# A change to a kernel

A Trainium2 kernel in raw Bass. Each change is traced through the code before it is run; then its result is given, and at the end why.

## The inputs

The reference program's inputs, by name, type and shape:

~~~text
x: float32 [64, 128, 256]
adj: int32 [64, 128, 128]
L0_gnn_attn_w: float32 [3, 512]
L0_gnn_attn_b: float32 [3]
L0_gnn_W1: float32 [3, 256, 1024]
L0_gnn_b1: float32 [3, 1024]
L0_gnn_W2: float32 [3, 1024, 256]
L0_gnn_b2: float32 [3, 256]
L0_gnn_g1: float32 [3, 256]
L0_gnn_beta1: float32 [3, 256]
L0_gnn_g2: float32 [3, 256]
L0_gnn_beta2: float32 [3, 256]
L1_gnn_W: float32 [256, 256]
L1_gnn_a: float32 [512, 1]
L2_gnn_weights: float32 [2, 256, 256]
L2_gnn_bias: float32 [16, 256]
L3_gnn_W: float32 [256, 256]
L3_gnn_b: float32 [256]
L3_gnn_attn: float32 [256, 256]
~~~

## The kernel

This version passes the check below. Parts that the changes do not touch are left out, as marked.

~~~python
import concourse.bass as bass
from concourse import mybir
from contextlib import ExitStack
F32, F16, BF16, I32 = mybir.dt.float32, mybir.dt.float16, mybir.dt.bfloat16, mybir.dt.int32
ALU, ACT, AX = mybir.AluOpType, mybir.ActivationFunctionType, mybir.AxisListType
B, N, D = 64, 128, 256
G = 4
NG = B // G
T = G * N
L = 3
KD = D // 128
H = 4 * D
KH = H // 128
STEPS = L * NG
EPS = 1e-5
SLOPE = 0.2
FAR = 9e15
WS = 64.0
HB = 3
def first_network(nc, xs, ident, half, bank, x, adj, attn_w, attn_b, w1, b1_down, w2, b2, g1, beta1, g2, beta2, g1_down, beta1_down):
    ctx = ExitStack()
    with ctx:
        def sb(name, shape, dt=F32):
            return ctx.enter_context(nc.sbuf_tensor(name, shape, dt))
        def sem(name):
            return ctx.enter_context(nc.semaphore(name))
        mask = sb("mask", [128, NG, G, N], BF16)
        w1h = sb("w1h", [128, L, KD, H], F16)
        w1l = sb("w1l", [128, L, KD, H], F16)
        w2h = sb("w2h", [128, L, KH, D], F16)
        w2l = sb("w2l", [128, L, KH, D], F16)
# ... lines 32 to 37 left out
        b1c = sb("b1c", [128, L, KH])
        g1c = sb("g1c", [128, L, KD])
        beta1c = sb("beta1c", [128, L, KD])
        gt = sb("gt", [128, 2, KH, T], F16)
        stage = gt[:, :, :, :].rearrange("p a k t -> p (a k t)").bitcast(F32)
        ht = sb("ht", [128, 2, KD, T], F16)
        htf = sb("htf", [128, KD, T])
        g32 = sb("g32", [128, HB, T])
        z = sb("z", [128, G, D])
        z2 = sb("z2", [128, G, D])
        hb = sb("hb", [128, 2, G, D])
        v = sb("v", [128, G, N])
        pts = sb("pts", [128, G, N])
# ... lines 51 to 67 left out
        ff = bank[3:5]
        agg = bank[5:7]
        sp = bank[7]
        def pair(banks, g):
            return banks[g // 2][:, (g % 2) * D:(g % 2 + 1) * D]
        par_in = sem("par_in")
        w_in = [sem(f"w_in{i}") for i in range(2)]
        x_in = [sem(f"x_in{i}") for i in range(2)]
        adj_in = [sem(f"adj_in{i}") for i in range(2)]
        adj_used = sem("adj_used")
        w_used = sem("w_used")
        w_split = sem("w_split")
        const_ready = sem("const_ready")
        init_chain = sem("init_chain")
        x_ready = sem("x_ready")
# ... lines 83 to 88 left out
        pt_ready = sem("pt_ready")
        pt_copied = sem("pt_copied")
# ... lines 91 to 96 left out
        hth_done = sem("hth_done")
        htl_done = sem("htl_done")
        hb_chain = sem("hb_chain")
        hb_ready = sem("hb_ready")
# ... lines 101 to 104 left out
        ff_ready = sem("ff_ready")
        ln2_chain = sem("ln2_chain")
        var2_ready = sem("var2_ready")
        rstd2_ready = sem("rstd2_ready")
        z2_ready = sem("z2_ready")
        x_chain = sem("x_chain")
        x_stored = sem("x_stored")
        block = ctx.enter_context(nc.Block())
        @block.sync
        def _(eng):
            def load_w(l):
                eng.dma_start(stage[:, 0:2048].rearrange("p (k h) -> p k h", k=KD),
                              w1[l].rearrange("(k p) h -> p k h", p=128)).then_inc(w_in[0], 16)
                eng.dma_start(stage[:, 2048:4096].rearrange("p (k d) -> p k d", k=KH),
                              w2[l].rearrange("(k p) d -> p k d", p=128)).then_inc(w_in[1], 16)
            def load_adj(g, b):
                eng.dma_start(adji[:, b, :, :], adj[g].rearrange("g i j -> i g j")).then_inc(adj_in[b], 16)
            def load_x(g, b):
                eng.dma_start(xs[:, g, :, :], x[g].rearrange("g n d -> n g d")).then_inc(x_in[b], 16)
            load_w(0)
            load_adj(0, 0)
            load_adj(1, 1)
            load_x(0, 0)
            load_x(1, 1)
            for g in range(2, NG):
                eng.wait_ge(adj_used, g - 1)
                load_adj(g, g % 2)
            for l in range(1, L):
                eng.wait_ge(w_used, 2 * l)
                eng.wait_ge(w_split, 2 * l)
                load_w(l)
            for g in range(NG):
                eng.wait_ge(x_in[g % 2], 16 * (g // 2 + 1))
                eng.sem_inc(x_ready, 1)
                if g + 2 < NG:
                    load_x(g + 2, g % 2)
            with eng.Fori(NG, STEPS) as s:
                eng.wait_ge(x_stored, s - (NG - 1))
                eng.sem_inc(x_ready, 1)
        @block.gpsimd
        def _(eng):
# ... lines 146 to 150 left out
            for tile, src in ((aw, attn_w), (g1b, g1), (betab, beta1), (junk_b2, b2), (g2b, g2), (beta2b, beta2)):
                eng.dma_start(tile[:, :, :], src.partition_broadcast(128)).then_inc(par_in, 16)
            eng.dma_start(ab[:, :], attn_b.partition_broadcast(128)).then_inc(par_in, 16)
            for tile, src in ((b1c, b1_down), (g1c, g1_down), (beta1c, beta1_down)):
                eng.dma_start(tile[:, :, :], src).then_inc(par_in, 16)
            eng.wait_ge(par_in, 16 * 10)
            eng.tensor_tensor(out=betab[:, :, :], in0=betab[:, :, :], in1=junk_b2[:, :, :], op=ALU.add)\
               .then_inc(hb_chain, 1)
            def wide(t, l):
                return t[:, l, :].unsqueeze(1).to_broadcast([128, G, D])
            def root(var_ready, rstd_ready, ve, rstd, s):
                eng.wait_ge(var_ready, s + 1)
                eng.tensor_tensor(out=rstd[:, :], in0=ve[:, :], in1=half[:, :], op=ALU.pow).then_inc(rstd_ready, 1)
            def gain1(s, l):
# ... lines 165 to 168 left out
                eng.tensor_tensor(out=hb[:, s & 1, :, :], in0=hb[:, s & 1, :, :], in1=wide(betab, l), op=ALU.add)\
                   .then_inc(hb_ready, 1)
            def gain2(s, slot, l):
                eng.wait_ge(z2_ready, s + 1)
                eng.tensor_tensor(out=xs[:, slot, :, :], in0=z2[:, :, :], in1=wide(g2b, l), op=ALU.mult)\
                   .then_inc(x_chain, 1)
                eng.wait_ge(x_chain, s + 1)
                eng.tensor_tensor(out=xs[:, slot, :, :], in0=xs[:, slot, :, :], in1=wide(beta2b, l), op=ALU.add)\
                   .then_inc(x_stored, 1)
            root(var1_ready, rstd1_ready, ve1, rstd1, 0)
            gain1(0, 0)
            def step(t, first=False, last=False):
                if not first:
                    u = t - 1
                    root(var2_ready, rstd2_ready, ve2, rstd2, u)
                    gain2(u, u & (NG - 1), layer(u))
                if not last:
                    s = t + 1
                    root(var1_ready, rstd1_ready, ve1, rstd1, s)
                    gain1(s, layer(s))
# ... lines 189 to 193 left out
            gain2(STEPS - 1, NG - 1, L - 1)
        @block.scalar
        def _(eng):
            for l in range(L):
                for i, dst in enumerate((w1h, w2h)):
                    eng.wait_ge(w_in[i], 16 * (l + 1))
                    eng.activation(dst[:, l, :, :].rearrange("p k h -> p (k h)"), stage[:, 2048 * i:2048 * (i + 1)],
                                   ACT.Copy, scale=WS).then_inc(w_used, 1)
            def exps(s):
                eng.wait_ge(scores_ready, s + 1)
                for g in range(G):
                    ins = eng.activation(v[:, g, :], v[:, g, :], ACT.Exp, bias=nm[:, g:g + 1],
                                         accum_out=rs[:, g:g + 1])
                ins.then_inc(exp_done, 1)
            def heads(s, l):
                for k in range(KD):
                    eng.wait_ge(ht_ready, KD * s + k + 1)
                    sc, bi = g1c[:, l, k:k + 1], beta1c[:, l, k:k + 1]
                    eng.activation(ht[:, 0, k, :], agg[k][:, :], ACT.Identity, scale=sc, bias=bi)
                    eng.activation(htf[:, k, :], agg[k][:, :], ACT.Identity, scale=sc, bias=bi).then_inc(hth_done, 1)
            def gelus(t, l, first=False):
                if not first:
                    eng.wait_ge(ff_ready, G * t)
                for m in range(KH):
                    eng.wait_ge(hid_ready, KH * t + m + 1)
                    if not (first and m < HB):
                        eng.wait_ge(gl_done, KH * t + reuse(m))
                    eng.activation(g32[:, m % HB, :], hid[m % HB][:, :], ACT.Gelu, scale=1.0 / WS,
                                   bias=b1c[:, l, m:m + 1]).then_inc(gelu_done, 1)
                    eng.wait_ge(gelu_done, KH * t + m + 1)
                    eng.activation(gt[:, 0, m, :], g32[:, m % HB, :], ACT.Copy).then_inc(gh_done, 1)
            eng.wait_ge(par_in, 16 * 10)
            exps(0)
            heads(0, 0)
            exps(1)
            gelus(0, 0, first=True)
            exps(2)
            heads(1, 0)
            with eng.Fori(1, STEPS - 2) as t:
                gelus(t, layer(t))
                exps(t + 2)
                heads(t + 1, layer(t + 1))
            gelus(STEPS - 2, L - 1)
            heads(STEPS - 1, L - 1)
            gelus(STEPS - 1, L - 1)
        @block.tensor
        def _(eng):
            def spread(s):
                eng.wait_ge(cols_done, 2 * G * (s + 1))
                for g in range(G):
                    ins = eng.matmul(sp[:, g * N:(g + 1) * N], sij[:, G + g:G + g + 1].to_broadcast([128, 128]),
                                     ident[:, :], start=True, stop=True)
                ins.then_inc(spread_ready, 1)
            def turn(s):
                eng.wait_ge(exp_done, s + 1)
                for g in range(G):
                    ins = eng.transpose(sp[:, g * N:(g + 1) * N], v[:, g, :], ident[:, :])
                ins.then_inc(pt_ready, 1)
            def gather(s, slot, first=False):
                eng.wait_ge(pt_copied, s + 1)
                eng.wait_ge(x_ready, s + 1)
                if not first:
                    eng.wait_ge(hth_done, KD * s)
                for g in range(G):
                    eng.matmul(pair(agg, g), pts[:, g, :], xs[:, slot, g, :], start=True, stop=True)\
                       .then_inc(agg_ready, 1)
            def heads(s):
                eng.wait_ge(z_ready, s + 1)
                for k in range(KD):
                    for g in range(G):
                        ins = eng.transpose(agg[k][:, g * N:(g + 1) * N], z[:, g, k * 128:(k + 1) * 128], ident[:, :])
                    ins.then_inc(ht_ready, 1)
            def up(t, l, first=False):
                for m in range(KH):
                    if m == 0:
                        eng.wait_ge(hth_done, KD * (t + 1))
                        eng.wait_ge(htl_done, KD * (t + 1))
                    if not (first and m < HB):
                        eng.wait_ge(gelu_done, KH * t + reuse(m))
                    n = 0
                    for k in range(KD):
                        for w, a in ((w1h, 0), (w1h, 1), (w1l, 0)):
                            ins = eng.matmul(hid[m % HB][:, :], w[:, l, k, m * 128:(m + 1) * 128], ht[:, a, k, :],
                                             start=(n == 0), stop=(n == 3 * KD - 1))
                            n += 1
                    ins.then_inc(hid_ready, 1)
            def down(t, l, g, first=False):
                if g == 0 and not first:
                    eng.wait_ge(z2_ready, t)
                for k in range(KH):
                    eng.wait_ge(gh_done, KH * t + k + 1) if g == 0 else None
                    eng.wait_ge(gl_done, KH * t + k + 1) if g == 0 else None
                    for a, w in ((0, w2h), (0, w2l), (1, w2h)):
                        ins = eng.matmul(pair(ff, g), gt[:, a, k, g * N:(g + 1) * N], w[:, l, k, :],
                                         start=(k == 0 and a == 0 and w is w2h), stop=(k == KH - 1 and a == 1))
                ins.then_inc(ff_ready, 1)
            eng.wait_ge(const_ready, 2)
            spread(0)
            turn(0)
            gather(0, 0, first=True)
            heads(0)
            spread(1)
            def step(t, l, first=False, more=2):
                up(t, l, first)
                if more >= 1:
                    turn(t + 1)
                    gather(t + 1, (t + 1) & (NG - 1))
                if more >= 2:
                    spread(t + 2)
                for g in range(G):
                    down(t, l, g, first)
                    if g == G - 2 and more >= 1:
                        heads(t + 1)
            eng.wait_ge(w_used, 2 * L)
            eng.wait_ge(w_split, 2 * L)
            step(0, 0, first=True)
            with eng.Fori(1, STEPS - 2) as t:
                step(t, layer(t))
            step(STEPS - 2, L - 1, more=1)
            step(STEPS - 1, L - 1, more=0)
        @block.vector
        def _(eng):
            def low_half(l, i, dst, high):
                eng.wait_ge(w_in[i], 16 * (l + 1))
                eng.wait_ge(w_used, 2 * l + i + 1)
                eng.scalar_tensor_tensor(out=dst[:, l, :, :].rearrange("p k h -> p (k h)"),
                                         in0=stage[:, 2048 * i:2048 * (i + 1)], scalar=WS,
                                         in1=high[:, l, :, :].rearrange("p k h -> p (k h)"),
                                         op0=ALU.mult, op1=ALU.subtract).then_inc(w_split, 1)
            low_half(0, 0, w1l, w1h)
            low_half(0, 1, w2l, w2h)
            eng.wait_ge(const_ready, 2)
            for g in range(NG):
                eng.wait_ge(adj_in[g % 2], 16 * (g // 2 + 1))
# ... lines 328 to 332 left out
                eng.wait_ge(adj_used, g + 1)
                eng.tensor_scalar(mask[:, g, :, :], edge, 1.0, FAR, ALU.subtract, ALU.mult).then_inc(init_chain, 1)
            for l in range(1, L):
                low_half(l, 0, w1l, w1h)
                low_half(l, 1, w2l, w2h)
            eng.wait_ge(par_in, 16 * 10)
            eng.wait_ge(init_chain, NG + 1)
            def cols(s, slot, l, first=False):
                eng.wait_ge(x_ready, s + 1)
                for g in range(G):
                    for a in range(2):
                        if not first or g:
                            eng.wait_ge(cols_done, 2 * G * s + 2 * g + a - 1)
                        ins = eng.scalar_tensor_tensor(out=junk[:, a, :], in0=xs[:, slot, g, :], scalar=1.0,
                                                       in1=aw[:, l, a * D:(a + 1) * D], op0=ALU.mult, op1=ALU.mult,
                                                       accum_out=sij[:, a * G + g:a * G + g + 1])
                        ins.then_inc(cols_done, 1)
            def scores(s, slot, l):
                eng.wait_ge(cols_done, 2 * G * (s + 1))
                eng.wait_ge(spread_ready, s + 1)
                eng.scalar_tensor_tensor(out=v[:, :, :], in0=sp[:, :].rearrange("p (g n) -> p g n", g=G),
                                         scalar=ab[:, l:l + 1] if isinstance(l, int) else ab[:, bass.ds(l, 1)],
                                         in1=sij[:, 0:G].unsqueeze(2).to_broadcast([128, G, N]),
                                         op0=ALU.add, op1=ALU.add).then_inc(score_chain, 1)
                eng.wait_ge(score_chain, 3 * s + 1)
                eng.scalar_tensor_tensor(out=v[:, :, :], in0=v[:, :, :], scalar=SLOPE, in1=v[:, :, :],
                                         op0=ALU.mult, op1=ALU.max).then_inc(score_chain, 1)
                eng.wait_ge(score_chain, 3 * s + 2)
                eng.tensor_tensor(out=v[:, :, :], in0=v[:, :, :], in1=mask[:, slot, :, :], op=ALU.add)\
                   .then_inc(score_chain, 1)
                eng.wait_ge(score_chain, 3 * s + 3)
                eng.tensor_reduce(nm[:, :], v[:, :, :], AX.X, ALU.max, negate=True).then_inc(scores_ready, 1)
            def pt_copy(s):
                eng.wait_ge(exp_done, s + 1)
                eng.reciprocal(rinv[:, :], rs[:, :]).then_inc(rinv_ready, 1)
                eng.wait_ge(pt_ready, s + 1)
                eng.tensor_copy(pts[:, :, :].rearrange("p g n -> p (g n)"), sp[:, :]).then_inc(pt_copied, 1)
            def moments(zt, st, mv, ve, chain, base, var_ready):
                for g in range(G):
                    eng.wait_ge(chain, base + G + g)
                    eng.bn_stats(st[:, g, :], zt[:, g, :]).then_inc(chain, 1)
                    if g:
                        ins = eng.bn_aggr(mv[:, g - 1, :], st[:, g - 1, :])
                ins.then_inc(chain, 1)
                eng.wait_ge(chain, base + 2 * G + 1)
                eng.tensor_scalar(ve[:, 0:G - 1], mv[:, 0:G - 1, 1], EPS, None, ALU.add)
                eng.bn_aggr(mv[:, G - 1, :], st[:, G - 1, :]).then_inc(chain, 1)
                eng.wait_ge(chain, base + 2 * G + 2)
                eng.tensor_scalar(ve[:, G - 1:G], mv[:, G - 1:G, 1], EPS, None, ALU.add).then_inc(var_ready, 1)
            def norm1(s, slot, first=False):
                if not first:
                    eng.wait_ge(hb_ready, s)
                    eng.wait_ge(ht_ready, KD * s)
                eng.wait_ge(rinv_ready, s + 1)
                for g in range(G):
                    eng.wait_ge(agg_ready, G * s + g // 2 * 2 + 2)
                    eng.scalar_tensor_tensor(out=z[:, g, :], in0=pair(agg, g), scalar=rinv[:, g:g + 1],
                                             in1=xs[:, slot, g, :], op0=ALU.mult, op1=ALU.add).then_inc(ln1_chain, 1)
                moments(z, st1, mv1, ve1, ln1_chain, (2 * G + 2) * s, var1_ready)
            def norm1_end(s):
                eng.wait_ge(rstd1_ready, s + 1)
                for g in range(G):
                    ins = eng.tensor_scalar(z[:, g, :], z[:, g, :], mv1[:, g, 0:1], rstd1[:, g:g + 1],
                                            ALU.subtract, ALU.mult)
                ins.then_inc(z_ready, 1)
            def head_low(s):
                for k in range(KD):
                    eng.wait_ge(hth_done, KD * s + k + 1)
                    eng.tensor_tensor(out=ht[:, 1, k, :], in0=htf[:, k, :], in1=ht[:, 0, k, :], op=ALU.subtract)\
                       .then_inc(htl_done, 1)
            def gelu_low(t, m):
                eng.wait_ge(gh_done, KH * t + m + 1)
                eng.tensor_tensor(out=gt[:, 1, m, :], in0=g32[:, m % HB, :], in1=gt[:, 0, m, :], op=ALU.subtract)\
                   .then_inc(gl_done, 1)
            def norm2(t):
                eng.wait_ge(hb_ready, t + 1)
                for i in range(2):
                    eng.wait_ge(ff_ready, G * t + 2 * i + 2)
                    eng.scalar_tensor_tensor(out=z2[:, 2 * i:2 * i + 2, :].rearrange("p g d -> p (g d)"),
                                             in0=ff[i][:, :], scalar=1.0 / WS,
                                             in1=hb[:, t & 1, 2 * i:2 * i + 2, :].rearrange("p g d -> p (g d)"),
                                             op0=ALU.mult, op1=ALU.add).then_inc(ln2_chain, 2)
                moments(z2, st2, mv2, ve2, ln2_chain, (2 * G + 2) * t, var2_ready)
            def norm2_end(t):
                eng.wait_ge(rstd2_ready, t + 1)
                for g in range(G):
                    ins = eng.tensor_scalar(z2[:, g, :], z2[:, g, :], mv2[:, g, 0:1], rstd2[:, g:g + 1],
                                            ALU.subtract, ALU.mult)
                ins.then_inc(z2_ready, 1)
            cols(0, 0, 0, first=True)
            scores(0, 0, 0)
            pt_copy(0)
            norm1(0, 0, first=True)
            norm1_end(0)
            head_low(0)
            cols(1, 1, 0)
            scores(1, 1, 0)
            def step(t, first=False, more=2):
                gelu_low(t, 0)
                if not first:
                    if_wait = t - 1
                    if not (isinstance(t, int) and t == 1):
                        eng.wait_ge(x_stored, t - 1)
                    norm2(if_wait)
                for m in (1, 2):
                    gelu_low(t, m)
                if not first:
                    norm2_end(t - 1)
                for m in (3, 4):
                    gelu_low(t, m)
                if more >= 2:
                    cols(t + 2, (t + 2) & (NG - 1), layer(t + 2))
                gelu_low(t, 5)
                gelu_low(t, 6)
                gelu_low(t, 7)
                if more >= 1:
                    pt_copy(t + 1)
                    norm1(t + 1, (t + 1) & (NG - 1))
                if more >= 2:
                    scores(t + 2, (t + 2) & (NG - 1), layer(t + 2))
                if more >= 1:
                    norm1_end(t + 1)
                    head_low(t + 1)
            step(0, first=True)
            step(1)
            with eng.Fori(2, STEPS - 2) as t:
                step(t)
            step(STEPS - 2, more=1)
            step(STEPS - 1, more=0)
            eng.wait_ge(x_stored, STEPS - 1)
            norm2(STEPS - 1)
            norm2_end(STEPS - 1)
def wait(eng, sem, value):
    if not isinstance(value, int) or value > 0:
        eng.wait_ge(sem, value)
def other_networks(nc, xs, ident, half, bank, x, adj, w1g, a1g, w2g, bias, w3, b3_down, b3, attn3, out):
    ctx = ExitStack()
    with ctx:
        def sb(name, shape, dt=F32):
            return ctx.enter_context(nc.sbuf_tensor(name, shape, dt))
        sems = {}
        def sem(name):
            sems[name] = ctx.enter_context(nc.semaphore(name))
            return sems[name]
# ... lines 477 to 541 left out
        def pair(banks, g):
            return banks[g // 2][:, (g % 2) * D:(g % 2 + 1) * D]
        def flat(t):
            return t[:, :, :].rearrange("p a b -> p (a b)")
        def half_of(t, i):
            return t[:, 2 * i:2 * i + 2, :].rearrange("p g d -> p (g d)")
        par_in = sem("par2_in")
# ... lines 549 to 592 left out
        block = ctx.enter_context(nc.Block())
        def steps(eng, step):
            for i in range(-3, 1):
                step(i)
# ... lines 597 to 600 left out
        def there(s):
            return not isinstance(s, int) or 0 <= s < NG
        @block.sync
        def _(eng):
            for dst, src in (
                (wf[:, :, :], w1g.rearrange("(k p) o -> p k o", p=128)),
                (ab2[:, :, :], a1g.partition_broadcast(128)),
                (wm2[:, :, :, :].rearrange("p w k o -> p (w k) o"), w2g.rearrange("(w k p) o -> p (w k) o", p=128, k=KD)),
                (wb[:, :, :], w3.rearrange("(k p) o -> p k o", p=128)),
                (wat[:, :, :], attn3.rearrange("(k p) o -> p k o", p=128)),
                (bb[:, :], b3.partition_broadcast(128)),
                (bc[:, :], b3_down),
            ):
                eng.dma_start(dst, src).then_inc(par_in, 16)
            eng.wait_ge(const_ready, 1)
            for c in range(4):
                eng.dma_start(biasm[32 * c:32 * c + 4, :], bias[c]).then_inc(par_in, 16)
            def load(s, b):
                eng.dma_start(adji[:, b, :, :], adj[s].rearrange("g i j -> i g j")).then_inc(adj_in[b], 16)
                eng.dma_start(xin[:, b, :, :], x[s].rearrange("g n d -> n g d")).then_inc(x_in[b], 16)
            def store(s):
                eng.wait_ge(n4.done, s + 1)
                eng.dma_start(out[s].rearrange("g n d -> n g d"), y[:, :, :]).then_inc(out_done, 16)
            load(0, 0)
            load(1, 1)
            for s in range(2, 6):
                eng.wait_ge(lab_ready, s - 1)
                eng.wait_ge(r1_ready, s - 1)
                load(s, s % 2)
            with eng.Fori(0, (NG - 6) // 2) as h:
                for b in range(2):
                    eng.wait_ge(lab_ready, 2 * h + 5 + b)
                    eng.wait_ge(r1_ready, 2 * h + 5 + b)
                    load(2 * h + 6 + b, b)
                    store(2 * h + b)
            for s in range(NG - 6, NG):
                store(s)
            eng.wait_ge(out_done, 16 * NG)
        @block.gpsimd
        def _(eng):
            eng.memset(biasm[:, :], 0.0).then_inc(const_ready, 1)
            eng.memset(pick[:, :, :], 0.0).then_inc(pick_chain, 1)
            eng.tensor_copy(identb[:, :], ident[:, :]).then_inc(const_ready, 1)
            eng.wait_ge(pick_chain, 1)
            eng.affine_select(out=pick[:, :, :], in_=pick[:, :, :], compare_op=ALU.not_equal, fill=1.0,
                              base=0, pattern=[[1, 4], [-1, 32]], channel_multiplier=0).then_inc(const_ready, 1)
            def root(n, s):
                if there(s):
                    eng.wait_ge(n.var_ready, s + 1)
                    eng.tensor_tensor(out=n.rstd[:, :], in0=n.ve[:, :], in1=half[:, :], op=ALU.pow)\
                       .then_inc(n.rstd_ready, 1)
            def enter(s, b):
                if there(s):
                    eng.wait_ge(adj_in[b], 16 * (s // 2 + 1) if isinstance(s, int) else ((s >> 1) + 1) * 16)
                    wait(eng, n1.done, s)
                    wait(eng, bscores, s - 3)
                    eng.tensor_copy(lab[:, s & 3, :, :], adji[:, b, :, :]).then_inc(lab_ready, 1)
                    eng.wait_ge(x_in[b], 16 * (s // 2 + 1) if isinstance(s, int) else ((s >> 1) + 1) * 16)
                    eng.tensor_tensor(out=r1[:, :, :], in0=xin[:, b, :, :], in1=xs[:, s, :, :], op=ALU.add)\
                       .then_inc(r1_ready, 1)
            def add_pos(s, total, total_ready, pos, pos_ready, raw):
                if there(s):
                    eng.wait_ge(total_ready, s + 1)
                    eng.wait_ge(pos_ready, s + 1)
                    eng.tensor_tensor(out=total[:, :, :], in0=total[:, :, :], in1=pos[:, :, :], op=ALU.add)\
                       .then_inc(raw, 1)
            def step(i, b):
                root(n2, i + 1)
                root(n4, i - 1)
                enter(i + 3, b)
                root(n3, i + 1)
                root(n1, i + 3)
                add_pos(i + 2, u2, fsum, posf, fpos, u2_raw)
                add_pos(i, y, bsum, posb, bpos, y_raw)
            for i in range(-3, 1):
                step(i, (i + 3) % 2)
            with eng.Fori(0, (NG - 4) // 2) as h:
                step(2 * h + 1, 0)
                step(2 * h + 2, 1)
            for i in range(NG - 3, NG + 1):
                step(i, 0)
        @block.scalar
        def _(eng):
            eng.wait_ge(par_in, 16 * 11)
            def banks_out(s, banks, ready, dst, done, bias_col=None):
                if there(s):
                    for k in range(2):
                        eng.wait_ge(ready, 2 * s + k + 1)
                        if bias_col is None:
                            eng.activation(dst(k), banks[k][:, :], ACT.Copy).then_inc(done, 1)
                        else:
                            eng.activation(dst(k), banks[k][:, :], ACT.Identity, bias=bias_col[:, k:k + 1])\
                               .then_inc(done, 1)
            def one_out(s, src, ready, dst, done):
                if there(s):
                    eng.wait_ge(ready, s + 1)
                    eng.activation(dst, src, ACT.Copy).then_inc(done, 1)
            def exps(s, vt, nm, rs, scores_ready, done):
                if there(s):
                    eng.wait_ge(scores_ready, s + 1)
                    for g in range(G):
                        ins = eng.activation(vt[:, g, :], vt[:, g, :], ACT.Exp, bias=nm[:, g:g + 1],
                                             accum_out=rs[:, g:g + 1])
                    ins.then_inc(done, 1)
            def elu(s, banks, agg_ready, ri, ri_ready, pos, pos_ready, neg, neg_ready, expn, raw):
                if there(s):
                    eng.wait_ge(ri_ready, s + 1)
                    wait(eng, raw, s)
                    for g in range(G):
                        eng.wait_ge(agg_ready, G * s + g // 2 * 2 + 2)
                        eng.wait_ge(neg_ready, 2 * s + g // 2 + 1)
                        ins = eng.activation(pos[:, g, :], pair(banks, g), ACT.Relu, scale=ri[:, g:g + 1])
                    ins.then_inc(pos_ready, 1)
                    eng.activation(flat(neg), flat(neg), ACT.Exp).then_inc(expn, 1)
            def step(i):
                banks_out(i + 2, fp, u1_turned, lambda k: u1t[:, k, :], u1t_done)
                one_out(i + 1, mp[0][:, :].bitcast(BF16)[:, 0:T], lab_turned, labt[:, :], labt_done)
                banks_out(i, bp, u3_turned, lambda k: u3t[:, k, :], u3t_done)
                banks_out(i + 2, fp, wh_ready, lambda k: half_of(wh, k), wh_done)
                one_out(i + 2, fs[:, 0:2 * G], ec_ready, ec[:, :], ec_done)
                banks_out(i, bp, hht_ready, lambda k: hht[:, k, :], hht_done, bc)
                one_out(i + 1, mp[1][:, :], cnt_ready, cnt[:, :], cnt_done)
                banks_out(i + 1, mp, u2_turned, lambda k: u2t[:, k, :], u2t_done)
                banks_out(i, bp, hat_ready, lambda k: hat[:, k, :], hat_done)
                exps(i + 2, vf, nmf, rsf, fscores, fexp)
                exps(i, vb, nmb, rsb, bscores, bexp)
                one_out(i + 2, fs[:, :], fturn, flat(ptf), fturn_done)
                elu(i + 2, fp, fagg, rif, fri, posf, fpos, negf, fneg, fexpn, u2_raw)
                one_out(i, bs[:, :], bturn, flat(ptb), bturn_done)
                elu(i, bp, bagg, rib, bri, posb, bpos, negb, bneg, bexpn, y_raw)
            steps(eng, step)
# ... lines 732 to 774 left out
            def spread(s):
                if there(s):
                    eng.wait_ge(ec_done, s + 1)
                    for g in range(G):
                        ins = eng.matmul(fs[:, g * N:(g + 1) * N],
                                         ec[:, 2 * g + 1:2 * g + 2].to_broadcast([128, 128]), ident[:, :],
                                         start=True, stop=True)
                    ins.then_inc(fspread, 1)
            def gather(s, pt, pt_done, feats, feats_done, feats_count, banks, ready):
                if there(s):
                    eng.wait_ge(pt_done, s + 1)
                    eng.wait_ge(feats_done, feats_count)
                    for g in range(G):
                        eng.matmul(pair(banks, g), pt[:, g, :], feats[:, g, :], start=True, stop=True)\
                           .then_inc(ready, 1)
# ... lines 790 to 833 left out
            def step(i):
                f, m, b = i + 2, i + 1, i
                turn_features(f, u1, n1.done, fp, u1_turned, fpos, f)
                turn_labels(m)
                turn_features(b, u3, n3.done, bp, u3_turned, bpos, b)
                project(f)
                across(b, wb, u3t, u3t_done, hht_ready)
                count(m)
                spread(f)
                if there(m):
                    eng.wait_ge(labt_done, m + 1)
                    eng.wait_ge(cnt_done, m + 1)
                turn_features(m, u2, n2.done, mp, u2_turned, r3_ready, 2 * m)
                across(b, wat, hht, hht_done, hat_ready)
                mid(m)
                along(b)
                back_scores(b)
                turn_probs(f, vf, ftop, fs, fturn)
                gather(f, ptf, fturn_done, wh, wh_done, 2 * f + 2, fp, fagg)
                turn_probs(b, vb, bexp, bs, bturn)
                gather(b, ptb, bturn_done, hh, hh_done, 2 * b + 2, bp, bagg)
# ... lines 855 to 866 left out
            def moments(s, n, src, ready):
                if there(s):
                    eng.wait_ge(ready, s + 1)
                    base = (G + 2) * s
                    for g in range(G):
                        if g:
                            eng.wait_ge(n.chain, base + g)
                        eng.bn_stats(n.st[:, g, :], src[:, g, :]).then_inc(n.chain, 1)
                        if g:
                            ins = eng.bn_aggr(n.mv[:, g - 1, :], n.st[:, g - 1, :])
                    ins.then_inc(n.chain, 1)
                    eng.wait_ge(n.chain, base + G + 1)
                    eng.tensor_scalar(n.ve[:, 0:G - 1], n.mv[:, 0:G - 1, 1], EPS, None, ALU.add)
                    eng.bn_aggr(n.mv[:, G - 1, :], n.st[:, G - 1, :]).then_inc(n.chain, 1)
                    eng.wait_ge(n.chain, base + G + 2)
                    eng.tensor_scalar(n.ve[:, G - 1:G], n.mv[:, G - 1:G, 1], EPS, None, ALU.add)\
                       .then_inc(n.var_ready, 1)
# ... lines 884 to 984 left out
            def step(i):
                f, m, b = i + 2, i + 1, i
                normed(b, n3, r3, u3, [(bsum, b)])
                normed(f, n1, r1, u1, [(fsum, f), (u1_turned, 2 * f)])
                moments(m, n2, u2, u2_raw)
                normed(m, n2, u2, u2)
                hots(m)
                moments(b - 1, n4, y, y_raw)
                normed(b - 1, n4, y, y)
                moments(f + 1, n1, r1, r1_ready)
                front_scores(f)
                largest(f)
                if there(m):
                    mid_sum(m)
                    eng.wait_ge(r3_ready, 2 * m + 2)
                moments(m, n3, r3, n2.done)
                add_bias(b)
                back_softmax(b)
                back_recip(b)
                negatives(f, fp, fagg, rif, fri, negf, fneg)
                less_one(f, negf, fexpn, u1, u2, fsum, [(u2_turned, 2 * f), (r3_ready, 2 * f)])
                negatives(b, bp, bagg, rib, bri, negb, bneg)
                less_one(b, negb, bexpn, u3, y, bsum, [(out_done, 16 * b)])
            steps(eng, step)
def layer(s):
    return s // NG if isinstance(s, int) else (s >> (NG.bit_length() - 1)).with_bounds(min_val=0, max_val=L - 1)
def reuse(m):
    held = [i for i in range(KH) if i % HB == m % HB]
    return m - HB + 1 if m >= HB else held[-1] - KH + 1
def build(nc, x, adj, first, others, out):
    with (
        nc.sbuf_tensor("xs", [128, NG, G, D], F32) as xs,
        nc.sbuf_tensor("ident", [128, 128], F32) as ident,
        nc.sbuf_tensor("half", [128, G], F32) as half,
        ExitStack() as ctx,
    ):
        bank = [ctx.enter_context(nc.psum_tensor(f"bank{i}", [128, T], F32)) for i in range(8)]
        first_network(nc, xs, ident, half, bank, x, adj, *first)
        other_networks(nc, xs, ident, half, bank, x, adj, *others, out)
def kernel(**inputs):
# ... lines 1025 to 1029 left out
    def give(name, shape=None, order=None, as_name=None):
# ... lines 1031 to 1037 left out
        return nc.dram_tensor(name, a.shape, mybir.dt.from_np(a.dtype), kind="ExternalInput").ap()
    def down(name):
        return give(name, (L, -1, 128), (2, 0, 1), name + "_down")
    x = give("x", (NG, G, N, D))
    adj = give("adj", (NG, G, N, N))
    first = [give("L0_gnn_attn_w"), give("L0_gnn_attn_b"), give("L0_gnn_W1"), down("L0_gnn_b1"), give("L0_gnn_W2"),
             give("L0_gnn_b2"), give("L0_gnn_g1"), give("L0_gnn_beta1"), give("L0_gnn_g2"), give("L0_gnn_beta2"),
             down("L0_gnn_g1"), down("L0_gnn_beta1")]
# ... lines 1046 to 1050 left out
    out = nc.dram_tensor("out", (NG, G, N, D), F32, kind="ExternalOutput").ap()
# ... lines 1052 to 1055 left out
~~~

## The check

Each version is built for the chip and then run in the instruction-level simulator with its race detector on. The run must end, and the outputs must be finite and agree with the reference within bounds. A version can fail by a data race, a semaphore race, a deadlock, NaN or inf, wrong values, a read of memory that it has not written, or a refusal by the build. The simulator fills memory that was never written with NaN and refuses most reads of bytes that still belong to an earlier tile.

## Change 1, to the kernel above

~~~diff
--- before.py
+++ after.py
@@ -17,6 +17,8 @@
 FAR = 9e15
 WS = 64.0
 HB = 3
+PT_AT = 2
+AGG_AT = 6
 def first_network(nc, xs, ident, half, bank, x, adj, attn_w, attn_b, w1, b1_down, w2, b2, g1, beta1, g2, beta2, g1_down, beta1_down):
     ctx = ExitStack()
     with ctx:
@@ -41,7 +43,6 @@
         gt = sb("gt", [128, 2, KH, T], F16)
         stage = gt[:, :, :, :].rearrange("p a k t -> p (a k t)").bitcast(F32)
         ht = sb("ht", [128, 2, KD, T], F16)
-        htf = sb("htf", [128, KD, T])
         g32 = sb("g32", [128, HB, T])
         z = sb("z", [128, G, D])
         z2 = sb("z2", [128, G, D])
@@ -76,6 +77,9 @@
         adj_in = [sem(f"adj_in{i}") for i in range(2)]
         adj_used = sem("adj_used")
         w_used = sem("w_used")
+        shift_ready = sem("shift_ready")
+        b1_ready = sem("b1_ready")
+        g1c_ready = sem("g1c_ready")
         w_split = sem("w_split")
         const_ready = sem("const_ready")
         init_chain = sem("init_chain")
@@ -130,8 +134,9 @@
                 eng.wait_ge(adj_used, g - 1)
                 load_adj(g, g % 2)
             for l in range(1, L):
-                eng.wait_ge(w_used, 2 * l)
-                eng.wait_ge(w_split, 2 * l)
+                eng.wait_ge(w_used, (KD + 1) * l)
+                eng.wait_ge(w_split, (KD + 1) * l)
+                eng.wait_ge(shift_ready, l)
                 load_w(l)
             for g in range(NG):
                 eng.wait_ge(x_in[g % 2], 16 * (g // 2 + 1))
@@ -194,24 +199,29 @@
             gain2(STEPS - 1, NG - 1, L - 1)
         @block.scalar
         def _(eng):
+            eng.wait_ge(g1c_ready, 1)
             for l in range(L):
-                for i, dst in enumerate((w1h, w2h)):
-                    eng.wait_ge(w_in[i], 16 * (l + 1))
-                    eng.activation(dst[:, l, :, :].rearrange("p k h -> p (k h)"), stage[:, 2048 * i:2048 * (i + 1)],
-                                   ACT.Copy, scale=WS).then_inc(w_used, 1)
+                eng.wait_ge(w_in[0], 16 * (l + 1))
+                for k in range(KD):
+                    eng.activation(w1h[:, l, k, :], stage[:, H * k:H * (k + 1)], ACT.Copy,
+                                   scale=g1c[:, l, k:k + 1]).then_inc(w_used, 1)
+                eng.wait_ge(w_in[1], 16 * (l + 1))
+                eng.activation(w2h[:, l, :, :].rearrange("p k h -> p (k h)"), stage[:, KD * H:2 * KD * H],
+                               ACT.Copy, scale=WS).then_inc(w_used, 1)
             def exps(s):
                 eng.wait_ge(scores_ready, s + 1)
                 for g in range(G):
                     ins = eng.activation(v[:, g, :], v[:, g, :], ACT.Exp, bias=nm[:, g:g + 1],
                                          accum_out=rs[:, g:g + 1])
                 ins.then_inc(exp_done, 1)
-            def heads(s, l):
+            def heads(s):
                 for k in range(KD):
                     eng.wait_ge(ht_ready, KD * s + k + 1)
-                    sc, bi = g1c[:, l, k:k + 1], beta1c[:, l, k:k + 1]
-                    eng.activation(ht[:, 0, k, :], agg[k][:, :], ACT.Identity, scale=sc, bias=bi)
-                    eng.activation(htf[:, k, :], agg[k][:, :], ACT.Identity, scale=sc, bias=bi).then_inc(hth_done, 1)
-            def gelus(t, l, first=False):
+                    eng.activation(ht[:, 0, k, :], agg[k][:, :], ACT.Copy).then_inc(hth_done, 1)
+            def pt_copy(s):
+                eng.wait_ge(pt_ready, s + 1)
+                eng.activation(pts[:, :, :].rearrange("p g n -> p (g n)"), sp[:, :], ACT.Copy).then_inc(pt_copied, 1)
+            def gelus(t, l, first=False, more=1):
                 if not first:
                     eng.wait_ge(ff_ready, G * t)
                 for m in range(KH):
@@ -222,20 +232,23 @@
                                    bias=b1c[:, l, m:m + 1]).then_inc(gelu_done, 1)
                     eng.wait_ge(gelu_done, KH * t + m + 1)
                     eng.activation(gt[:, 0, m, :], g32[:, m % HB, :], ACT.Copy).then_inc(gh_done, 1)
-            eng.wait_ge(par_in, 16 * 10)
+                    if m == PT_AT and more:
+                        pt_copy(t + 1)
             exps(0)
-            heads(0, 0)
+            pt_copy(0)
+            heads(0)
             exps(1)
+            eng.wait_ge(b1_ready, L)
             gelus(0, 0, first=True)
+            heads(1)
             exps(2)
-            heads(1, 0)
             with eng.Fori(1, STEPS - 2) as t:
                 gelus(t, layer(t))
+                heads(t + 1)
                 exps(t + 2)
-                heads(t + 1, layer(t + 1))
             gelus(STEPS - 2, L - 1)
-            heads(STEPS - 1, L - 1)
-            gelus(STEPS - 1, L - 1)
+            heads(STEPS - 1)
+            gelus(STEPS - 1, L - 1, more=0)
         @block.tensor
         def _(eng):
             def spread(s):
@@ -253,20 +266,26 @@
                 eng.wait_ge(pt_copied, s + 1)
                 eng.wait_ge(x_ready, s + 1)
                 if not first:
-                    eng.wait_ge(hth_done, KD * s)
+                    eng.wait_ge(htl_done, KD * s)
                 for g in range(G):
                     eng.matmul(pair(agg, g), pts[:, g, :], xs[:, slot, g, :], start=True, stop=True)\
                        .then_inc(agg_ready, 1)
+            def shift(l):
+                eng.wait_ge(w_in[0], 16 * (l + 1))
+                for m in range(KH):
+                    for k in range(KD):
+                        ins = eng.matmul(ff[0][:, KH * l + m:KH * l + m + 1], stage[:, H * k + 128 * m:H * k + 128 * (m + 1)],
+                                         beta1c[:, l, k:k + 1], start=(k == 0), stop=(k == KD - 1))
+                ins.then_inc(shift_ready, 1)
             def heads(s):
                 eng.wait_ge(z_ready, s + 1)
                 for k in range(KD):
                     for g in range(G):
                         ins = eng.transpose(agg[k][:, g * N:(g + 1) * N], z[:, g, k * 128:(k + 1) * 128], ident[:, :])
                     ins.then_inc(ht_ready, 1)
-            def up(t, l, first=False):
+            def up(t, l, first, more):
                 for m in range(KH):
                     if m == 0:
-                        eng.wait_ge(hth_done, KD * (t + 1))
                         eng.wait_ge(htl_done, KD * (t + 1))
                     if not (first and m < HB):
                         eng.wait_ge(gelu_done, KH * t + reuse(m))
@@ -277,9 +296,13 @@
                                              start=(n == 0), stop=(n == 3 * KD - 1))
                             n += 1
                     ins.then_inc(hid_ready, 1)
+                    if m == PT_AT and more >= 1:
+                        turn(t + 1)
+                    if m == AGG_AT and more >= 1:
+                        gather(t + 1, (t + 1) & (NG - 1))
             def down(t, l, g, first=False):
-                if g == 0 and not first:
-                    eng.wait_ge(z2_ready, t)
+                if g == 0:
+                    eng.wait_ge(b1_ready, L) if first else eng.wait_ge(z2_ready, t)
                 for k in range(KH):
                     eng.wait_ge(gh_done, KH * t + k + 1) if g == 0 else None
                     eng.wait_ge(gl_done, KH * t + k + 1) if g == 0 else None
@@ -288,24 +311,24 @@
                                          start=(k == 0 and a == 0 and w is w2h), stop=(k == KH - 1 and a == 1))
                 ins.then_inc(ff_ready, 1)
             eng.wait_ge(const_ready, 2)
+            eng.wait_ge(par_in, 16 * 10)
+            for l in range(L):
+                shift(l)
             spread(0)
             turn(0)
             gather(0, 0, first=True)
             heads(0)
             spread(1)
             def step(t, l, first=False, more=2):
-                up(t, l, first)
-                if more >= 1:
-                    turn(t + 1)
-                    gather(t + 1, (t + 1) & (NG - 1))
-                if more >= 2:
-                    spread(t + 2)
+                up(t, l, first, more)
                 for g in range(G):
                     down(t, l, g, first)
+                    if g == 1 and more >= 2:
+                        spread(t + 2)
                     if g == G - 2 and more >= 1:
                         heads(t + 1)
-            eng.wait_ge(w_used, 2 * L)
-            eng.wait_ge(w_split, 2 * L)
+            eng.wait_ge(w_used, (KD + 1) * L)
+            eng.wait_ge(w_split, (KD + 1) * L)
             step(0, 0, first=True)
             with eng.Fori(1, STEPS - 2) as t:
                 step(t, layer(t))
@@ -313,15 +336,25 @@
             step(STEPS - 1, L - 1, more=0)
         @block.vector
         def _(eng):
-            def low_half(l, i, dst, high):
-                eng.wait_ge(w_in[i], 16 * (l + 1))
-                eng.wait_ge(w_used, 2 * l + i + 1)
-                eng.scalar_tensor_tensor(out=dst[:, l, :, :].rearrange("p k h -> p (k h)"),
-                                         in0=stage[:, 2048 * i:2048 * (i + 1)], scalar=WS,
-                                         in1=high[:, l, :, :].rearrange("p k h -> p (k h)"),
+            def low_halves(l):
+                for k in range(KD):
+                    eng.wait_ge(w_used, (KD + 1) * l + k + 1)
+                    eng.scalar_tensor_tensor(out=w1l[:, l, k, :], in0=stage[:, H * k:H * (k + 1)],
+                                             scalar=g1c[:, l, k:k + 1], in1=w1h[:, l, k, :],
+                                             op0=ALU.mult, op1=ALU.subtract).then_inc(w_split, 1)
+                eng.wait_ge(w_used, (KD + 1) * (l + 1))
+                eng.scalar_tensor_tensor(out=w2l[:, l, :, :].rearrange("p k h -> p (k h)"),
+                                         in0=stage[:, KD * H:2 * KD * H], scalar=WS,
+                                         in1=w2h[:, l, :, :].rearrange("p k h -> p (k h)"),
                                          op0=ALU.mult, op1=ALU.subtract).then_inc(w_split, 1)
-            low_half(0, 0, w1l, w1h)
-            low_half(0, 1, w2l, w2h)
+            def shift(l):
+                eng.wait_ge(shift_ready, l + 1)
+                eng.tensor_tensor(out=b1c[:, l, :], in0=b1c[:, l, :], in1=ff[0][:, KH * l:KH * (l + 1)], op=ALU.add)\
+                   .then_inc(b1_ready, 1)
+            eng.wait_ge(par_in, 16 * 10)
+            eng.tensor_scalar(g1c[:, :, :], g1c[:, :, :], WS, None, ALU.mult).then_inc(g1c_ready, 1)
+            eng.wait_ge(g1c_ready, 1)
+            low_halves(0)
             eng.wait_ge(const_ready, 2)
             for g in range(NG):
                 eng.wait_ge(adj_in[g % 2], 16 * (g // 2 + 1))
@@ -333,9 +366,7 @@
                 eng.wait_ge(adj_used, g + 1)
                 eng.tensor_scalar(mask[:, g, :, :], edge, 1.0, FAR, ALU.subtract, ALU.mult).then_inc(init_chain, 1)
             for l in range(1, L):
-                low_half(l, 0, w1l, w1h)
-                low_half(l, 1, w2l, w2h)
-            eng.wait_ge(par_in, 16 * 10)
+                low_halves(l)
             eng.wait_ge(init_chain, NG + 1)
             def cols(s, slot, l, first=False):
                 eng.wait_ge(x_ready, s + 1)
@@ -362,11 +393,9 @@
                    .then_inc(score_chain, 1)
                 eng.wait_ge(score_chain, 3 * s + 3)
                 eng.tensor_reduce(nm[:, :], v[:, :, :], AX.X, ALU.max, negate=True).then_inc(scores_ready, 1)
-            def pt_copy(s):
+            def recip(s):
                 eng.wait_ge(exp_done, s + 1)
                 eng.reciprocal(rinv[:, :], rs[:, :]).then_inc(rinv_ready, 1)
-                eng.wait_ge(pt_ready, s + 1)
-                eng.tensor_copy(pts[:, :, :].rearrange("p g n -> p (g n)"), sp[:, :]).then_inc(pt_copied, 1)
             def moments(zt, st, mv, ve, chain, base, var_ready):
                 for g in range(G):
                     eng.wait_ge(chain, base + G + g)
@@ -379,7 +408,7 @@
                 eng.bn_aggr(mv[:, G - 1, :], st[:, G - 1, :]).then_inc(chain, 1)
                 eng.wait_ge(chain, base + 2 * G + 2)
                 eng.tensor_scalar(ve[:, G - 1:G], mv[:, G - 1:G, 1], EPS, None, ALU.add).then_inc(var_ready, 1)
-            def norm1(s, slot, first=False):
+            def gathered(s, slot, first=False):
                 if not first:
                     eng.wait_ge(hb_ready, s)
                     eng.wait_ge(ht_ready, KD * s)
@@ -388,6 +417,7 @@
                     eng.wait_ge(agg_ready, G * s + g // 2 * 2 + 2)
                     eng.scalar_tensor_tensor(out=z[:, g, :], in0=pair(agg, g), scalar=rinv[:, g:g + 1],
                                              in1=xs[:, slot, g, :], op0=ALU.mult, op1=ALU.add).then_inc(ln1_chain, 1)
+            def norm1(s):
                 moments(z, st1, mv1, ve1, ln1_chain, (2 * G + 2) * s, var1_ready)
             def norm1_end(s):
                 eng.wait_ge(rstd1_ready, s + 1)
@@ -398,20 +428,23 @@
             def head_low(s):
                 for k in range(KD):
                     eng.wait_ge(hth_done, KD * s + k + 1)
-                    eng.tensor_tensor(out=ht[:, 1, k, :], in0=htf[:, k, :], in1=ht[:, 0, k, :], op=ALU.subtract)\
+                    eng.tensor_tensor(out=ht[:, 1, k, :], in0=agg[k][:, :], in1=ht[:, 0, k, :], op=ALU.subtract)\
                        .then_inc(htl_done, 1)
             def gelu_low(t, m):
                 eng.wait_ge(gh_done, KH * t + m + 1)
                 eng.tensor_tensor(out=gt[:, 1, m, :], in0=g32[:, m % HB, :], in1=gt[:, 0, m, :], op=ALU.subtract)\
                    .then_inc(gl_done, 1)
+            def residual2(t, i, first=False):
+                if i == 0:
+                    eng.wait_ge(hb_ready, t + 1)
+                    if not first:
+                        eng.wait_ge(x_stored, t)
+                eng.wait_ge(ff_ready, G * t + 2 * i + 2)
+                eng.scalar_tensor_tensor(out=z2[:, 2 * i:2 * i + 2, :].rearrange("p g d -> p (g d)"),
+                                         in0=ff[i][:, :], scalar=1.0 / WS,
+                                         in1=hb[:, t & 1, 2 * i:2 * i + 2, :].rearrange("p g d -> p (g d)"),
+                                         op0=ALU.mult, op1=ALU.add).then_inc(ln2_chain, 2)
             def norm2(t):
-                eng.wait_ge(hb_ready, t + 1)
-                for i in range(2):
-                    eng.wait_ge(ff_ready, G * t + 2 * i + 2)
-                    eng.scalar_tensor_tensor(out=z2[:, 2 * i:2 * i + 2, :].rearrange("p g d -> p (g d)"),
-                                             in0=ff[i][:, :], scalar=1.0 / WS,
-                                             in1=hb[:, t & 1, 2 * i:2 * i + 2, :].rearrange("p g d -> p (g d)"),
-                                             op0=ALU.mult, op1=ALU.add).then_inc(ln2_chain, 2)
                 moments(z2, st2, mv2, ve2, ln2_chain, (2 * G + 2) * t, var2_ready)
             def norm2_end(t):
                 eng.wait_ge(rstd2_ready, t + 1)
@@ -421,45 +454,46 @@
                 ins.then_inc(z2_ready, 1)
             cols(0, 0, 0, first=True)
             scores(0, 0, 0)
-            pt_copy(0)
-            norm1(0, 0, first=True)
+            recip(0)
+            gathered(0, 0, first=True)
+            norm1(0)
             norm1_end(0)
             head_low(0)
             cols(1, 1, 0)
             scores(1, 1, 0)
+            for l in range(L):
+                shift(l)
             def step(t, first=False, more=2):
+                if not first:
+                    residual2(t - 1, 1)
+                    norm2(t - 1)
                 gelu_low(t, 0)
-                if not first:
-                    if_wait = t - 1
-                    if not (isinstance(t, int) and t == 1):
-                        eng.wait_ge(x_stored, t - 1)
-                    norm2(if_wait)
-                for m in (1, 2):
-                    gelu_low(t, m)
+                gelu_low(t, 1)
                 if not first:
                     norm2_end(t - 1)
-                for m in (3, 4):
+                for m in range(2, KH - 1):
                     gelu_low(t, m)
+                if more >= 1:
+                    recip(t + 1)
+                    gathered(t + 1, (t + 1) & (NG - 1))
+                gelu_low(t, KH - 1)
+                if more >= 1:
+                    norm1(t + 1)
                 if more >= 2:
                     cols(t + 2, (t + 2) & (NG - 1), layer(t + 2))
-                gelu_low(t, 5)
-                gelu_low(t, 6)
-                gelu_low(t, 7)
                 if more >= 1:
-                    pt_copy(t + 1)
-                    norm1(t + 1, (t + 1) & (NG - 1))
+                    norm1_end(t + 1)
                 if more >= 2:
                     scores(t + 2, (t + 2) & (NG - 1), layer(t + 2))
+                residual2(t, 0, first)
                 if more >= 1:
-                    norm1_end(t + 1)
                     head_low(t + 1)
             step(0, first=True)
-            step(1)
-            with eng.Fori(2, STEPS - 2) as t:
+            with eng.Fori(1, STEPS - 2) as t:
                 step(t)
             step(STEPS - 2, more=1)
             step(STEPS - 1, more=0)
-            eng.wait_ge(x_stored, STEPS - 1)
+            residual2(STEPS - 1, 1)
             norm2(STEPS - 1)
             norm2_end(STEPS - 1)
 def wait(eng, sem, value):
~~~

### Trace

1. The hunks in order.
 - Constants `PT_AT = 2` and `AGG_AT = 6`; buffer `htf` removed.
 - New semaphores `shift_ready`, `b1_ready`, `g1c_ready`.
 - Sync: `load_w` waits on counts of 3 per layer, plus `shift_ready`.
 - Scalar: `w1h` scaled by `g1c`; `heads` becomes a plain copy; `pt_copy` arrives, inside `gelus`; `heads(t+1)` precedes `exps(t+2)`.
 - Tensor: `shift` writes `ff[0]`; `turn` and `gather` move into `up`; `spread` moves after `down` g=1; `hth_done` waits become `htl_done`.
 - Vector: `low_halves`, `shift`, `recip`, `gathered` and `residual2` are split out; `head_low` reads `agg`; `step` is reordered and its Fori starts at 1.

2. Algebra of the folded gain. `w1h + w1l` is W1·g1·64, since `g1c` is multiplied by WS in place. `gelus` scales by 1/WS. Matmul `stage[:, H*k+128*m : ...]` against `beta1c[:, l, k:k+1]` gives sum over d of W1[d, 128m+p]·beta1[d], at column 8l+m, which is the layout of `b1c[p, l, m]`. Columns 0 to 23 fit in the bank. `hb` still takes its gain and beta on GpSimd from other tensors. Values agree.

3. PSUM flags of `shift`. Each m has `start` at k=0 and `stop` at k=1, with no other group open in the bank. The next m's start clears the written bits of the bank, but not the data, as the Trainium skill's PSUM page states, so column m survives to be read.

4. Setup ordering. `g1c` arrives by `par_in` (6+1+3 = 10 DMAs, 160). Vector waits 160, multiplies, increments `g1c_ready` and waits on it itself; Scalar waits on it before the first scale operand. Scalar lost its own `par_in` wait; its remaining small operand `b1c` is guarded by `b1_ready >= 3`. Tensor waits on 160 before `beta1c`. `g1c` has no unscaled reader left.

5. Does `stage` get overwritten while read? Per layer there are three `w_used`, three `w_split` and one `shift_ready`; `load_w(1)` waits 3, 3, 1 and `load_w(2)` waits 6, 6, 2. `low_halves` dropped its `w_in` wait, but `w_used >= 3l+k+1` comes from Scalar, which waited on `w_in`. At the end `gt` aliases `stage`: `gelus(0)` waits on `b1_ready` 3, incremented by Vector after all `low_halves` and after `shift_ready` 3. Every reader is finished.

6. Operands. Scalar `Copy` with a [128,1] scale: the ScalarE page gives per-partition pointer operands for scale. The `shift` add and `head_low` each take one PSUM input and one SBUF input, within the one-PSUM-input rule. Both `shift` matmul operands are fp32, output 128×1. Outputs `ht` go to SBUF. All engine and memory pairs are legal.

7. Startup, possible cycle? Vector needs `w_used` 3, supplied by Scalar; adjacency loads need `adj_used`, after `low_halves(0)`; `load_w(1)` needs Tensor's `shift(0)`, which needs only constants, parameters and `w_in[0]` 16. Then x loads, `cols(0)`, `spread(0)`, `scores(0)`, `exps(0)`, `turn(0)`, `pt_copy(0)`, `gather(0)`, `gathered(0)`, `heads(0)`, `head_low(0)`, `cols(1)`, `spread(1)`, `scores(1)`, `exps(1)`, Vector `shift`, `b1_ready` 3, `gelus(0)`. `down(0,0)` waits on `b1_ready` before overwriting `ff[0]`. No cycle.

8. Trip t=1, front half. Scalar has run `exps(2)` before `gelus(1)`. Tensor runs `up` m=0..2, then `turn(2)` with `exp_done >= 3`; Scalar after m=2 waits `pt_ready >= 3`. `gather(2)` after m=6 waits `pt_copied >= 3`, `x_ready >= 3`, `htl_done >= 4`. Up m=6 needs `gelu_done` 8+4, and gelu 3 follows `pt_copy(2)`, which depends only on m=2. Vector's `gathered(2)` sits before `gelu_low(1,7)`, but `gather` needs no gelu 7, so it closes. Gelu 7 needs `gl_done` 8+5, supplied before `gathered`.

9. Trip t=1, back half. `down(1,0)` needs `gl_done` 16 and `z2_ready` 1, both earlier on Vector. `spread(3)` after g=1 needs `cols_done` 32, and `cols(3)` is issued after `norm1(2)`. `norm1_end(2)` waits on GpSimd's root, which follows `gain2(0)`, satisfied by `z2_ready` 1. `scores(3)` needs `spread_ready` 4. `heads(2)` follows g=2 with `z_ready` 3. `residual2(1,0)` needs `ff_ready` 6, `x_stored` 1, `hb_ready` 2. `head_low(2)` then needs `hth_done` 5, 6; Scalar reaches `heads(2)` before `exps(3)`. All advance.

10. Are `pts`, `sp` and `v` free when written? `pt_copy(2)` writes `pts` after `pt_ready`, incremented by `turn(2)`, later on Tensor than `gather(1)`; matmuls complete in program order per the TensorE page. `spread(3)` writes `sp` after `gather(2)` waited `pt_copied` 3. `scores(3)` rewrites `v` after `spread_ready` 4, which follows `turn(2)`. `recip(2)` read `rs` before `scores_ready` 4 lets `exps(3)` write it.

11. `agg` without `htf`: `head_low(s)` k reads `agg[k]` after `hth_done` 2s+k+1, so Scalar has left that bank and works at most on the other one. `gather(s+1)` waits `htl_done` 2(s+1), which implies both readers ended. `heads(s)` transposes over `agg` only after `z_ready`, hence after `gathered`. `ht` is rewritten only after transposes queued behind `up(t)`. No bank meeting.

12. `z2`, `ff` and `ln2_chain`. `residual2` adds 2 in each half, `moments` adds 4+1+1, 10 per step; bases 10t match waits from 10t+4. `norm2(t-1)` is complete before `residual2(t,0)` adds, so no wait meets foreign increments. `z2` rewrite waits `x_stored` t, the end of `gain2(t-1)`. Half 0 reads `ff[0]` while Tensor writes `ff[1]`; half 1 waits 4t+4. `down(t+1,0)` waits `z2_ready` t+1. For `hb`, `gain1(t+1)` rewrites the parity of t-1; part of `gain1` is left out, but its `z` input comes after `residual2(t-1,1)` on Vector.

13. Last trips. The loop covers 1..45; `exps(47)` and `heads(46)` run at t=45. `gelus(46)` does `pt_copy(47)`, matching Tensor's `more=1`; `gelus(47, more=0)` and `step(47, more=0)` skip it. `residual2(47,0)` waits `x_stored` 47, supplied by `gain2(46)`; then `residual2(47,1)`, `norm2(47)` and `norm2_end(47)` release the closing `gain2(47)`. Increment totals balance.

14. Weighing: no fault follows. The riskiest new access is `head_low` reading `agg` in PSUM, closed by `eng.wait_ge(htl_done, KD * s)` in `gather`; next is the `stage` alias, closed by `eng.wait_ge(b1_ready, L)`. The remaining doubt is a build rule on `Copy` with a pointer scale or on the one-column matmul. The forecast is a pass.

Verdict before the run: it passes the check (chance of passing: 86 in 100).

### Result

The version passed the check.

## Why change 1 passed

A near version deadlocked:

~~~text
DeadlockException: Deadlock detected!
simulate(): machine quiescent with 50 timeline(s) still parked — deadlock:
  core 0 I-1738: parked on SemWait { wait: SyncWait { sync_type: semaphore, id: 108, ant_name: Some("w_used"), wait_mode: sem_ge_imm, wait_value: Some(7), wait_reg: None }, receive_overhead_ns: 7 }
  core 0 I-174: parked on SemWait { wait: SyncWait { sync_type: semaphore, id: 126, ant_name: Some("var1_ready"), wait_mode: sem_ge_imm, wait_value: Some(1), wait_reg: None }, receive_overhead_ns: 35 }
[cut]
~~~

From that version to this one:

~~~diff
--- before.py
+++ after.py
@@ -313,5 +313,6 @@
             eng.wait_ge(const_ready, 2)
             eng.wait_ge(par_in, 16 * 10)
-            shift(0)
+            for l in range(L):
+                shift(l)
             spread(0)
             turn(0)
@@ -319,6 +320,4 @@
             heads(0)
             spread(1)
-            shift(1)
-            shift(2)
             def step(t, l, first=False, more=2):
                 up(t, l, first, more)
~~~

The place most easily broken is startup, where `load_w(2)` waits on `shift_ready` 2. That count needs Tensor to have issued `shift(1)`. Vector runs `low_halves(l)` for l = 1 and 2 before `cols(0)`, and Tensor's `spread(0)` waits `cols_done` 8, which only `cols(0)` supplies.

This version keeps `for l in range(L): shift(l)` ahead of `spread(0)`. Each `shift(l)` then needs only `const_ready`, `par_in` and `w_in[0]` at 16(l+1), so the reloads and the weight splitting finish without Tensor first meeting `spread(0)`.

The near version issued only `shift(0)` there and put `shift(1)` and `shift(2)` after `spread(1)`. `load_w(1)` passed on `shift_ready` 1, but `load_w(2)` waited for 2. Without that load Scalar could not do layer 2's first `w1h` activation, so `w_used` stayed below 7. The message shows a wait on `w_used` 7, which is `(KD + 1) * l + k + 1` for l=2, k=0, in `low_halves(2)` on Vector. Vector therefore never reached `cols(0)`, and Tensor stood at `spread(0)`. The parked `var1_ready` 1 wait follows: it is GpSimd's `root` for step 0, which needs `norm1(0)`.

The rule, from the code and the message, is that an instruction behind a blocked one on a queue cannot release it.

The trace in hindsight. The forecast was right. Step 7 decided it, but incompletely: it followed `load_w(1)` to `shift(0)` and closed with "No cycle" without following `load_w(2)` to `shift(1)`. Step 5 had printed the deciding wait, "`load_w(2)` waits 6, 6, 2", but used it for overwriting only. Step 14 ranked the `agg` read and the `stage` alias as riskiest and passed over this cycle.

Steps 2 and 12 lean on the partly omitted `gain1`; step 7's `adj_used` increments and step 13's closing GpSimd calls also touch omitted lines. The pass settles step 14's doubts for the build and simulator: `Copy` with a per-partition scale and the one-column matmul were accepted. The check does not run either on a chip.

To carry over. When a buffer reload gains a wait on a new consumer, follow every reload, not just the first, to the instruction that releases it, and check that nothing ahead of that instruction on its queue depends on the reload.
